# A change to a kernel

A Trainium2 kernel in raw Bass. Each change is traced through the code before it is run; then its result is given, and at the end why.

## The inputs

From the reference program:

~~~python
kernel_name = 'mk_xattn_ffn_d4_seqx_r8_612d60'
~~~

The reference program's inputs, by name, type and shape:

~~~text
x: float32 [8, 128, 128]
ctx_1024: float32 [8, 128, 128]
L0_xattn_wq_w: float32 [128, 128]
L0_xattn_wq_b: float32 [128]
L0_xattn_wk_w: float32 [128, 128]
L0_xattn_wk_b: float32 [128]
L0_xattn_wv_w: float32 [128, 128]
L0_xattn_wv_b: float32 [128]
L0_xattn_wo_w: float32 [128, 128]
L0_xattn_wo_b: float32 [128]
L0_ffn_Wg: float32 [128, 8]
L0_ffn_gamma: float32 [8, 128]
L0_ffn_beta: float32 [8, 128]
L0_ffn_W1: float32 [8, 128, 512]
L0_ffn_b1: float32 [8, 512]
L0_ffn_W2: float32 [8, 512, 128]
L0_ffn_b2: float32 [8, 128]
L1_xattn_Wk: float32 [128, 128]
L1_xattn_bk: float32 [128]
L1_xattn_Wv: float32 [128, 128]
L1_xattn_bv: float32 [128]
L1_xattn_Wq: float32 [16, 128, 128]
L1_xattn_bq: float32 [16, 128]
L1_xattn_Wo: float32 [2048, 128]
L1_xattn_bo: float32 [128]
L1_xattn_Wg: float32 [128, 512]
L1_xattn_bg: float32 [512]
L1_xattn_Wl: float32 [128, 512]
L1_xattn_bl: float32 [512]
L1_xattn_Wm: float32 [512, 128]
L1_xattn_bm: float32 [128]
L1_xattn_g1: float32 [128]
L1_xattn_b1: float32 [128]
L1_xattn_g2: float32 [128]
L1_xattn_b2: float32 [128]
L1_ffn_Wg: float32 [128, 16]
L1_ffn_bg: float32 [16]
L1_ffn_bias: float32 [16]
L1_ffn_W1: float32 [16, 128, 256]
L1_ffn_b1: float32 [16, 256]
L1_ffn_W2: float32 [16, 256, 128]
L1_ffn_b2: float32 [16, 128]
L2_xattn_Wq: float32 [128, 128]
L2_xattn_bq: float32 [128]
L2_xattn_Wk: float32 [128, 128]
L2_xattn_bk: float32 [128]
L2_xattn_Wv: float32 [128, 128]
L2_xattn_bv: float32 [128]
L2_xattn_Wo: float32 [128, 128]
L2_xattn_bo: float32 [128]
L2_ffn_router_w: float32 [8, 128]
L2_ffn_w_gate: float32 [8, 128, 512]
L2_ffn_w_up: float32 [8, 128, 512]
L2_ffn_w_down: float32 [8, 512, 128]
L3_xattn_w_sim: float32 [384]
L3_xattn_b_sim: float32 [1]
L3_xattn_W_qv: float32 [512, 128]
L3_xattn_b_qv: float32 [128]
L3_ffn_router_w: float32 [8, 128]
L3_ffn_router_b: float32 [8]
L3_ffn_w1: float32 [8, 128, 512]
L3_ffn_b1: float32 [8, 512]
L3_ffn_w2: float32 [8, 512, 128]
L3_ffn_b2: float32 [8, 128]
L3_ffn_gamma: float32 [128]
L3_ffn_beta: float32 [128]
~~~

## The kernel

This version passes the check below. Parts that the changes do not touch are left out, as marked.

~~~python
import concourse.bass as bass
from concourse import mybir
from contextlib import ExitStack
NB, P, D = 8, 128, 128
T = NB * P
H = 16
DH = D // H
E0, F0 = 8, 512
E1, F1 = 16, 256
E2, F2 = 8, 512
F3 = 512
FM = 512
# ... lines 13 to 17 left out
    at = 0
# ... lines 19 to 22 left out
_place(COLS, [("bq0", 1), ("bk0", 1), ("gamma0", E0), ("beta0", E0 + 1), ("b1_0", E0 * F0 // P),
              ("bk1", 1), ("bq1", H), ("bg1", FM // P), ("bl1", FM // P), ("b1_1", E1 * F1 // P),
              ("bq2", 1), ("bk2", 1), ("w1s", 1), ("w2s", 1), ("w3s", 1), ("b1_3", F3 // P)])
_place(ROWS, [("bv0", D), ("bo0", D), ("bv1", D), ("bo1", D), ("bm1", D), ("g1", D), ("be1", D),
# ... lines 27 to 37 left out
def pipelined(eng, order, groups, iterations, close):
    for stage, n, back in stages(order, groups, True, False):
        stage(0, n)
    close()
    if iterations > 1:
        with eng.Fori(1, iterations) as it:
            for stage, n, back in stages(order, groups, True, True):
                stage(it - back, n)
            close()
    for stage, n, back in stages(order, groups, False, True):
        stage(iterations - 1, n)
    close()
class Steps:
    def __init__(self, eng, sem):
        self.eng, self.sem, self.n = eng, sem, 0
# ... lines 53 to 60 left out
def build(nc, x_in, ctx_in, ctxT_in, cols_in, rows_in, sq_in, w0_in, w1q_in, w1o_in, w1m_in, w1_in,
# ... lines 62 to 69 left out
    with ctx:
        def sb(name, shape, dt=F32):
            return ctx.enter_context(nc.sbuf_tensor(name, shape, dt))
        def sem(name):
            return ctx.enter_context(nc.semaphore(name))
# ... lines 75 to 80 left out
        iv = sb("values_ctx", [P, NB, D])
        mv = sb("values_state", [P, NB, D])
        xm = iv
# ... lines 84 to 91 left out
        scratch = sb("scratch", [P, 10, 512])
        hT_all = sb("hidden", [P, 2, 4, 512])
        def part(at, **sizes):
            return scratch[:, at:at + 2, :].rearrange("p a (h t) -> p a h t", **sizes)
# ... lines 96 to 105 left out
        qmk = part(2, t=P)
        mva = part(4, t=D)
        heads = part(6, t=D)
        y_wide = scratch[:, 8, :]
        hT = hT_all
        normed = scratch[:, 4:8, :].rearrange("p (s a) t -> p s (a t)", s=2)
# ... lines 112 to 117 left out
        cw_wide = scratch[:, 0:4, :].rearrange("p (s a) t -> p s (a t)", s=2)
# ... lines 119 to 128 left out
        headsT_hi, headsT_lo, headsT_hi32 = h_hi[:, 4:6, :], h_lo[:, 4:6, :], h_hi32[:, 4:6, :]
        wq_hi = (in_hi[:, 1, :], w_hi[:, 1, :])
        wq_lo = (in_lo[:, 1, :], w_lo[:, 1, :])
        wo_hi = (w2_hi[:, :, :].rearrange("p a t -> p (a t)"), h_hi[:, 6:8, :].rearrange("p a t -> p (a t)"))
        wo_lo = (w2_lo[:, :, :].rearrange("p a t -> p (a t)"), h_lo[:, 6:8, :].rearrange("p a t -> p (a t)"))
        def head_part(pair, h):
            return pair[h // 8][:, h % 8 * D:(h % 8 + 1) * D]
        def head_group(raw, k):
            return raw[:, 8 * k:8 * k + 8, :].rearrange("p h d -> p (h d)")
# ... lines 138 to 144 stand in the diff
        mean_var = sb("mean_var", [P, NB, 2])
        var_eps = sb("var_eps", [P, NB])
        rstd = sb("rstd", [P, NB])
        neg_max = sb("neg_max", [P, 8, 4])
        neg_max8 = neg_max[:, :, :].rearrange("p (n a) i -> p n (a i)", a=2)
        UNITS = 2 * NB
        r_wide = sb("inverse_sums_wide", [P, 4, H, DH])
        r_spread = scratch[:, 8:10, :].rearrange("p a t -> p (a t)")
        out_copy = sb("att_unscaled", [D, 2, P])
# ... lines 154 to 180 left out
        def col(name, i=0, n=1):
            at = COLS[name][0] + i
            return cols[:, bass.ds(at, n)] if not isinstance(at, int) else cols[:, at:at + n]
# ... lines 184 to 198 left out
        bank = [banks[i // 2][:, i % 2, :] for i in range(8)]
# ... lines 200 to 217 left out
        dve_steps = sem("dve_steps")
# ... lines 219 to 231 left out
        values_copied = sem("values_copied")
# ... lines 233 to 242 left out
        v_ready = [sem("v_ready_plain"), sem("v_ready_pruned")]
        out_done = [sem("out_done_plain"), sem("out_done_pruned")]
        out_copied = [sem("out_copied_plain"), sem("out_copied_pruned")]
        sums_done = sem("sums_done")
        ranked_read = sem("ranked_read")
        kept_ready = sem("kept_ready")
        keptT_done = sem("keptT_done")
        v_kept_ready = sem("v_kept_ready")
        y_attn_done = sem("y_attn_done")
# ... lines 252 to 257 stand in the diff
        wide_probsT_ready = sem("wide_probsT_ready")
        qmk_ready = sem("qmk_ready")
        self_w_ready = sem("self_w_ready")
        mva_ready = sem("mva_ready")
        pv_done = sem("pv_done")
        heads_ready = sem("heads_ready")
        headsT_done = sem("headsT_done")
        headsT_ready = sem("headsT_ready")
        wo_done = sem("wo_done")
        router_done = sem("router_done")
# ... lines 268 to 342 left out
        class FFN:
            def __init__(self, experts, width, gated, first, bias, up_bias):
                self.E, self.FC, self.gated = experts, width // P, gated
                self.first, self.bias, self.up_bias = first, bias, up_bias
# ... lines 347 to 367 left out
        class Experts(FFN):
            def __init__(self, experts, width, gated, first, bias, before, cw_rows):
                super().__init__(experts, width, gated, first, bias, None)
# ... lines 371 to 535 left out
        def _(pool):
            st = Steps(pool, pool_steps)
            pool.memset(ident[:, :], 0.0).then_inc(st.sem, st.one())
            pool.memset(head_mask[:, :], 1.0).then_inc(st.sem, st.one())
            pool.memset(neg_half[:, :], -0.5).then_inc(st.sem, st.one())
            pool.memset(ones[:, :], 1.0).then_inc(st.sem, st.one())
# ... lines 542 to 545 left out
            pool.affine_select(out=ident[:, :], in_=ident[:, :], compare_op=ALU.not_equal,
# ... lines 547 to 574 left out
            def narrow_attention(prune):
                def spread_queries_keys(it, n):
# ... lines 577 to 582 left out
                    for masked, keys in ((k_mask_hi, in_hi), (k_mask_lo, in_lo)):
                        pool.tensor_tensor(masked[:, at, :, :],
                                           keys[:, 0, tok][:, None, :].broadcast_to([D, 4, P]),
                                           head_mask[:, :, None].broadcast_to([D, 4, P]), ALU.mult)\
                            .then_inc(st.sem, st.one())
                    if n % 8 == 0:
                        pool.wait_ge(queries_ready, 2 * prune + n // 8 + 1)
                    pool.tensor_copy(q_b_hi[:, at, :], qT[:, tok]).then_inc(st.sem, st.one())
                    pool.wait_ge(st.sem, st.n)
                    pool.tensor_tensor(q_b_lo[:, at, :], qT[:, tok], q_b_hi[:, at, :],
# ... lines 593 to 599 stand in the diff
                        pool.wait_ge(out_done[prune], n // 2 - 1)
                    four = [P, 4, 4, 32]
                    v_b = iv[:, n // 2, :].rearrange("p (j c) -> p j c", j=4)
                    pool.tensor_tensor(v_wide[:, n // 2 % 2, :, :].rearrange("p (j i) c -> p j i c", j=4),
                                       v_b[:, :, None, :].broadcast_to(four),
                                       slot_mask[:, None, :, :].broadcast_to(four), ALU.mult)\
                        .then_inc(v_ready[prune], 1)
                def widen(it, n):
                    pool.wait_ge(inverse_ready[prune], n + 1)
                    if prune and n >= 8:
# ... lines 610 to 614 left out
                def add_bias(it, n):
                    pool.tensor_tensor(x[:, :, :], x[:, :, :], row_b("bo2" if prune else "bo0"), ALU.add)\
                        .then_inc(x_bias_ready, 1)
                batches = range(0, UNITS, 2)
                if prune:
                    pipelined(pool, [(spread_queries_keys, batches, 0), (add_bias, (0,), 3),
# ... lines 621 to 623 left out
                else:
                    pipelined(pool, [(spread_queries_keys, batches, 0), (add_bias, (0,), 5),
# ... lines 626 to 689 left out
            def mlp_rows():
                pool.wait_ge(rows_wanted, 1)
                pool.sem_inc(rows_wanted, -1)
                pool.tensor_tensor(mv[:, :, :], xm[:, :, :], row_b("bm1"), ALU.add).then_inc(rows_added, 1)
                pool.tensor_tensor(x[:, :, :], x[:, :, :], row_b("be2"), ALU.add).then_inc(rows_added, 1)
# ... lines 695 to 703 left out
            def wide_attention():
                def self_products(it, n):
                    if n % 16 == 0:
                        pool.wait_ge(keys_ready, 3 + n // 16)
                    pool.wait_ge(qh_ready, n + 1)
                    tok = slice(n // 16 * 512, n // 16 * 512 + 512)
                    pool.tensor_tensor(scratch[:, 2 + n % 2, :], scratch[:, n % 2, :], qT[:, tok], ALU.mult)\
# ... lines 711 to 719 left out
                def add_row(it, n):
                    four = slice(0, 4) if n == 9 else slice(4, 8)
                    pool.tensor_tensor(xn[:, four, :], xn[:, four, :],
                                       row("bo1")[:, None, :].broadcast_to([P, 4, D]), ALU.add)\
# ... lines 724 to 742 left out
                pipelined(pool, [(lambda it, n: inverse_roots((0,)), (15,), 12), (self_values, range(32), 4),
# ... lines 744 to 761 left out
            pool.memset(scratch[:, 8:10, :], 0.0).then_inc(st.sem, st.one())
# ... lines 763 to 777 left out
        def _(act):
            st = Steps(act, act_steps)
            def evacuate_transposed(dst, also=(), split=False, at=0):
                for half in range(2):
# ... lines 782 to 784 left out
                    act.activation(dst[:, tokens], bank[at + half][:, :], ACT.Copy).then_inc(st.sem, st.one())
                    if split:
                        act.activation(in_hi[:, 0, tokens], bank[at + half][:, :], ACT.Copy)\
# ... lines 788 to 795 left out
            def enter_halves(f, begun=False):
                def take(half):
# ... lines 798 to 801 left out
                    act.activation(in_hi[:, 0, tokens], source, ACT.Copy).then_inc(st.sem, st.one())
                    act.activation(xnT[:, tokens], source, ACT.Copy).then_inc(st.sem, st.one())
# ... lines 804 to 809 left out
            def enter_narrow(prune):
                for half in range(2):
                    tokens = slice(half * 512, (half + 1) * 512)
                    act.wait_ge(keys_projected, 2 * prune + half + 1)
                    act.activation(in_hi[:, 0, tokens], bank[2 + half][:, :], ACT.Identity,
                                   bias=col("bk2" if prune else "bk0")).then_inc(keys_rounded, 1)
                for half in range(2):
# ... lines 817 to 819 left out
                    act.activation(xnT[:, tokens], bank[half][:, :], ACT.Copy).then_inc(feat_ready, 1)
            def narrow_attention(prune):
                def exps(it, n):
                    act.wait_ge(neg_max_ready[prune], n + 1)
                    for i in range(8):
                        h = 8 * (n % 2) + i
                        act.activation(prob[:, n // 2 % 2, h, :], b8(n % (2 if prune else 3))[:, i, :], ACT.Exp,
                                       bias=neg_max8[:, n % 4, i:i + 1],
                                       accum_out=z[:, n // 2 % 2, h:h + 1]).then_inc(exps_done[prune], 1)
                def copy_first(it, n):
                    act.wait_ge(first_turned[prune], n + 1)
                    h = 8 * (n % 2)
                    act.activation(probT_all[n // 4 % 2][:, n // 2 % 2, h:h + 4, :], b4(6), ACT.Copy)\
                        .then_inc(first_copied[prune], 1)
                if prune:
                    pipelined(act, [(exps, range(UNITS), 1), (copy_first, range(UNITS), 2)], UNITS, 1, st.close)
                else:
                    pipelined(act, [(exps, range(UNITS), 1)], UNITS, 1, st.close)
            def round_heads():
                act.wait_ge(w1_attn_loaded, 32)
                for raw, hi in ((wq1, wq_hi), (wo1, wo_hi)):
                    for k in range(2):
                        act.activation(hi[k], head_group(raw, k), ACT.Copy).then_inc(attn_rounded, 1)
            def evacuate_context_keys():
                for half in range(2):
                    act.wait_ge(projected_act, half + 1)
                    act.activation(kT[:, half * 512:(half + 1) * 512], bank[2 + half][:, :], ACT.Identity,
                                   bias=col("bk1")).then_inc(keys_ready, 1)
            def evacuate_state_keys(it, half):
                act.wait_ge(projected_act, half + 3)
                act.activation(qT[:, half * 512:(half + 1) * 512], bank[2 + half][:, :], ACT.Identity,
                               bias=col("bk1")).then_inc(keys_ready, 1)
            def take_tokens(it, half):
                act.wait_ge(transposed, 1)
                act.sem_inc(transposed, -1)
                tokens = slice(half * 512, (half + 1) * 512)
                act.activation(xnT[:, tokens], bank[4 + half][:, :], ACT.Copy).then_inc(feat_ready, 1)
# ... lines 857 to 862 stand in the diff
                        .then_inc(wide_probsT_ready, 1)
                def round_headsT(it, n):
                    act.wait_ge(headsT_done, n + 1)
                    act.activation(headsT_hi[:, n % 2, :], bank[5][:, :], ACT.Copy).then_inc(headsT_hi_ready, 1)
                def copy_sums(it, n):
                    act.wait_ge(wo_done, 1 + n // 16)
                    act.activation(y_wide, bank[6][:, :], ACT.Copy).then_inc(y_copied, 1)
                def exps(it, n):
                    act.wait_ge(wide_max_ready, n + 1)
                    for i in range(4):
                        act.activation(prob[:, 0, 4 * (n % 2) + i, :], b4(1 + n % 2)[:, i, :],
                                       ACT.Exp, bias=neg_max[:, n % 8, i:i + 1], scale=SC1,
                                       accum_out=z[:, 0, 4 * (n % 2) + i:4 * (n % 2) + i + 1])\
                            .then_inc(wide_probs_ready, 1)
                    act.activation(self_exp[:, n % 2, :], self_arg[:, n % 2, :], ACT.Exp)\
# ... lines 878 to 884 stand in the diff
                act.wait_ge(gap_ready, 1)
                act.sem_inc(gap_ready, -1)
                act.activation(gap_exp[:, :], gap[:, :], ACT.Exp).then_inc(gap_exp_ready, 1)
            def ffn(f, enter=True, begun=False):
                tokens_in = enter_halves(f, begun) if enter else None
                def hidden(i, n):
                    half, e = n % 2, 2 * i + n // 2
                    for fc in range(f.FC):
                        if tokens_in and isinstance(i, int) and i == 0 and (n, fc) == f.second_half_at():
# ... lines 894 to 896 left out
                        kw = {"bias": col(f.bias, e * f.FC + fc)} if f.bias else {}
# ... lines 898 to 903 left out
            def mixed(f):
                tokens_in = enter_halves(f)
                def first_layer(s, fc):
# ... lines 907 to 910 left out
                    kw = {"bias": col(f.bias, e * f.FC + fc)} if f.bias else {}
                    act.activation(h_full[:, j, :], bank[f.hidden_bank(s, fc)][:, :], f.first, **kw)\
                        .then_inc(first_ready, 1)
                def high_part(s, fc):
                    j = f.slot(s, fc)
                    act.wait_ge(weighted_ready, f.weighted_count(s, fc))
                    if f.gated:
                        act.activation(h_hi[:, j, :], bank[f.up_bank(s, fc)][:, :], ACT.Copy).then_inc(hi_ready, 1)
# ... lines 919 to 925 left out
                def round_first(e):
# ... lines 927 to 930 left out
                    act.activation(w_hi[:, e % 2, n], w_in[:, n], ACT.Copy).then_inc(w1_rounded, 1)
                def round_second(e):
# ... lines 933 to 937 left out
                    act.activation(w2_hi[:, e % 2, n], w_out[:, e % 2, n], ACT.Copy).then_inc(w2_rounded, 1)
                def copy_weights():
                    for half in range(2):
                        act.wait_ge(cw_turned, f.at["turned"] + half + 1)
                        act.activation(cwT[0:f.E, half * 512:(half + 1) * 512],
                                       bank[f.turned[half]][0:f.E, :], ACT.Copy).then_inc(cw_rows_ready, 1)
# ... lines 944 to 976 left out
                for half in range(2):
                    act.wait_ge(outputs_done, f.outputs_count(f.steps - 2 + half))
                    act.activation(y_feat[:, 4 * half:4 * half + 4, :], b4(f.sums[half]), ACT.Copy)\
# ... lines 980 to 983 left out
            for dst, half, at, done in ((xnT, 0, 4, feat_ready), (kT, 0, 6, feat_ready_dve),
# ... lines 985 to 987 left out
                act.activation(dst[:, half * 512:(half + 1) * 512], bank[at][:, :], ACT.Copy).then_inc(done, 1)
# ... lines 989 to 991 left out
            take_tokens(0, 0)
            evacuate_state_keys(0, 0)
# ... lines 994 to 1001 left out
            for g in range(2):
                act.wait_ge(x3_neg, 1)
                act.sem_inc(x3_neg, -1)
                for i in range(4):
                    b = 4 * g + i
                    act.activation(prob[:, 0, b, :], b4(g)[:, i, :], ACT.Exp,
                                   bias=neg_max[:, g, i:i + 1], accum_out=z[:, 0, b:b + 1])\
# ... lines 1009 to 1013 left out
            act.activation(batt2[:, :], batt[:, :], ACT.Exp, bias=bstat[:, 0:1],
# ... lines 1015 to 1019 left out
        def _(pe):
            def mm(o, l, rh, start=True, stop=True, **kw):
                return pe.matmul(o, l, rh, start=start, stop=stop, **kw)
            def transpose_half(half, src, at):
                pe.wait_ge(norm_tok_ready, 1)
                pe.sem_inc(norm_tok_ready, -1)
                for i in range(4):
                    t = pe.transpose(b4(at)[:, i, :], src[:, 4 * half + i, :], ident[:, :])
# ... lines 1028 to 1031 left out
            def project(weight, src, at, halves=(0, 1), done=projected):
                for half in halves:
                    mm(bank[at + half][:, :], weight, src[:, half * 512:(half + 1) * 512])\
                        .then_inc(done, 1)
            def project_tok(weight, src, at, halves=(0, 1)):
                for b in range(4 * halves[0], 4 * halves[-1] + 4):
                    m = mm(b4(at + b // 4)[:, b % 4, :], src[:, b * P:(b + 1) * P], weight)
                    if b % 4 == 3:
                        m.then_inc(projected, 1)
            def split_products(o, left, right, start, stop):
                mm(o, left(LOW), right(HIGH), start=start, stop=False)
                mm(o, left(HIGH), right(LOW), start=False, stop=False)
                return mm(o, left(HIGH), right(HIGH), start=False, stop=stop)
            def attention_output(prune, weight, half, at):
                pe.wait_ge(out_copied[prune], (2 if prune else 4) * (half + 1))
                for i in range(4):
                    b = 4 * half + i
                    m = mm(b4(at)[:, i, :], attT[:, b * P:(b + 1) * P], weight)
                m.then_inc(y_attn_done, 1)
            def narrow_attention(prune):
# ... lines 1052 to 1054 left out
                def scores(it, n):
# ... lines 1056 to 1058 left out
                    if n == 2 and not prune:
                        pe.wait_ge(values_copied, 2)
# ... lines 1061 to 1065 left out
                    for left, right in ((q_b_lo, k_mask_hi), (q_b_hi, k_mask_lo), (q_b_hi, k_mask_hi)):
                        for g in range(2):
                            p = slice(32 * (2 * (n % 2) + g), 32 * (2 * (n % 2) + g) + 32)
                            m = mm(banks[n % slots][:, g, :], left[p, at, :],
# ... lines 1070 to 1072 left out
                def turn(it, n):
# ... lines 1074 to 1078 left out
                    for part, done in ((0, first_turned), (1, second_turned)):
# ... lines 1080 to 1083 left out
                        for i in range(4):
                            t = pe.transpose(b4(6 + part)[:, i, :],
                                             prob[:, n // 2 % 2, 8 * (n % 2) + 4 * part + i, :], ident[:, :])
                        t.then_inc(done[prune], 1)
                def head_outputs(o, source, turned, at):
                    for i in range(4):
                        for j in range(4):
                            h = 4 * j + i
                            m = mm(o[32 * j:32 * j + 32, :], source[:, at, h, :], turned[:, at, h, :],
                                   start=(i == 0), stop=(i == 3))
                    return m
                def values(it, n):
                    pe.wait_ge(inverse_wide_ready[prune], n + 1)
                    pe.wait_ge(v_ready[prune], n // 2 + 1)
                    pe.wait_ge(second_copied[prune], n + 1)
                    at = n // 2 % 2
                    pe.transpose(bank[7][:, 256:256 + P],
                                 r_wide[:, n // 2 % 4, :, :].rearrange("p h d -> p (h d)"), ident[:, :])
                    head_outputs(bank[7][:, 0:P], v_wide, probT_all[0], at).then_inc(out_done[prune], 1)
# ... lines 1103 to 1109 stand in the diff
                        own = slice(32 * (i % 4), 32 * (i % 4) + 32)
                        m = mm(bank[4 + n // 4 % 2][own, 0:P], inverse_column(n, i),
                               prob[:, n // 2 % 2, 8 * (n % 2) + i, :],
                               start=(n % 4 == 0 and i < 4), stop=(n % 4 == 3 and i >= 4))
                    m.then_inc(sums_done, 1)
                def turn_kept(it, n):
                    pe.wait_ge(kept_ready, n // 4 + 1)
                    pe.transpose(bank[4 + n // 4 % 2][:, P:2 * P], kept[:, :], ident[:, :])\
                        .then_inc(keptT_done, 1)
                def values_kept(it, n):
# ... lines 1120 to 1124 left out
                    for at in range(2):
                        pe.transpose(out_bank[:, at * P:at * P + P],
                                     r_wide[:, n // 4 % 2 * 2 + at, :, :].rearrange("p h d -> p (h d)"), ident[:, :])
# ... lines 1128 to 1139 left out
                if prune:
                    pipelined(pe, [(scores, range(UNITS), 0), (rest_queries, (0,), 0),
# ... lines 1142 to 1145 left out
                else:
                    pipelined(pe, [(scores, range(UNITS), 0), (rest_queries, (0,), 0),
                                   (values, range(1, UNITS, 2), 3), (turn, range(UNITS), 2),
                                   (first_output, (0,), 17)], UNITS, 1, lambda: None)
            def wide_attention():
                def queries(it, n):
                    h, tokens = n % 16, slice(n // 16 * 512, n // 16 * 512 + 512)
                    if n % 16 == 0:
                        pe.wait_ge(input_ready, 1)
                        pe.sem_inc(input_ready, -1)
                    if n == 0:
                        pe.wait_ge(attn_split, 1)
                    elif n == 8:
                        pe.wait_ge(attn_split, 3)
                    split_products(bank[0][:, :], lambda part: head_part((wq_lo, wq_hi)[part], h),
                                   lambda part: (in_lo, in_hi)[part][:, 0, tokens], True, True)\
                        .then_inc(heads_q_done, 1)
                def turn_state(it, n):
                    transpose_half(1, xn, 5)
                def state_rest(it, n):
                    pe.wait_ge(feat_ready, 1)
                    pe.sem_inc(feat_ready, -1)
                    project(w("wk1"), xnT, 2, (1,), projected_act)
                    project_tok(w("wv1"), xnT, 4, (0,))
                    pe.wait_ge(keys_ready, 4)
                    project_tok(w("wv1"), xnT, 4, (1,))
# ... lines 1172 to 1182 stand in the diff
                        b = n // 16 * 4 + i
                        mm(b4(1 + n % 2)[:, i, :], qh[:, n % 2, i, :], kT[:, b * P:(b + 1) * P])
                def turn(it, n):
                    pe.wait_ge(wide_probs_ready, 5 * (n + 1))
                    if n == 20:
                        pe.wait_ge(y_read, 1)
                    for i in range(4):
                        t = pe.transpose(b4(3)[:, i, :], prob[:, 0, 4 * (n % 2) + i, :], ident[:, :])
                    t.then_inc(wide_probsT_done, 1)
                def values(it, n):
# ... lines 1193 to 1195 left out
                    for i in range(4):
                        m = mm(b4(4)[:, i, :], probT[:, 0, 4 * (n % 2) + i, :], iv[:, n // 16 * 4 + i, :])
                    m.then_inc(pv_done, 1)
                def turn_heads(it, n):
                    pe.wait_ge(heads_ready, 4 * (n + 1))
                    for i in range(4):
                        t = pe.transpose(b4(5)[:, i, :], heads[:, n % 2, i, :], ident[:, :])
# ... lines 1203 to 1215 left out
                    if h == H - 1:
                        m.then_inc(wo_done, 1)
                def turn_sums(it, n):
                    pe.wait_ge(y_copied, 1 + n // 16)
                    for i in range(4):
                        t = pe.transpose(b4(3)[:, i, :], y_wide[:, i * P:(i + 1) * P], ident[:, :])
                    t.then_inc(y_turned, 1)
                def enter_mlp(it, n):
                    pe.wait_ge(wide_max_ready, 32)
# ... lines 1225 to 1230 stand in the diff
                for b in range(NB):
                    m = mm(bank[at][:, b * experts:(b + 1) * experts], src[:, b * P:(b + 1) * P], weight)
                m.then_inc(router_done, 1)
            def turn_weights(experts):
                pe.wait_ge(cw_ready, 1)
                pe.sem_inc(cw_ready, -1)
                pe.wait_ge(logits_read, 1)
                pe.sem_inc(logits_read, -1)
                pe.wait_ge(y_free, 3)
                pe.sem_inc(y_free, -2)
                for b in range(NB):
                    t = pe.transpose(b4(4 + b // 4)[0:experts, b % 4, :], cw[:, b, 0:experts], ident[:, :])
                t.then_inc(cwT_done, 1)
            def bias_products(b2, experts):
# ... lines 1245 to 1249 left out
                for b in range(NB):
                    m = mm(b4(4 + b // 4)[:, b % 4, :], cwT[0:experts, b * P:(b + 1) * P], b2[0:experts, :])
                m.then_inc(bias_done, 1)
            def ffn(f, b2=None, source=None, router=None):
# ... lines 1254 to 1284 left out
                def output(i, n):
# ... lines 1286 to 1293 left out
                    for t in range(4):
                        tokens = slice(t * P, (t + 1) * P)
                        for fc in range(f.FC):
                            m = mm(b4(f.output_bank(n))[:, t, :], hT[:, half, fc, tokens], f.w2(sub, fc),
# ... lines 1298 to 1331 left out
            def mixed(f, b2, source, router):
# ... lines 1333 to 1373 left out
                def turn_weights():
# ... lines 1375 to 1378 left out
                    for half in range(2):
                        if f.gated and half == 1:
                            pe.wait_ge(outputs_read, f.read_count(0))
                        for i in range(4):
                            t = pe.transpose(b4(f.turned[half])[0:f.E, i, :], cw[:, 4 * half + i, 0:f.E],
                                             ident[:, :])
                        t.then_inc(cw_turned, 1)
                def plain_output(s):
# ... lines 1387 to 1400 left out
                    for t in range(4):
                        for fc in range(f.FC):
                            m = mm(b4(f.plain_banks[s])[:, t, :], h_full[:, f.slot(s, fc), t * P:(t + 1) * P],
                                   f.w2(sub, fc), start=(fc == 0), stop=(fc == f.FC - 1))
                    m.then_inc(outputs_done, 1)
                def output(s):
# ... lines 1407 to 1414 left out
                    if opening and b2:
                        pe.wait_ge(b2_loaded, 32)
                        mm(o, b2[0:f.E, :], cwT[0:f.E, half * 512:(half + 1) * 512], start=True, stop=False)
                        opening = False
                    for fc in range(f.FC):
                        w2 = slice(fc * D, (fc + 1) * D)
                        pe.wait_ge(hi_ready, f.hi_count(s, fc))
                        mm(o, w2_lo[:, e % 2, w2], h_hi[:, f.slot(s, fc), :], start=opening, stop=False)
                        opening = False
                        mm(o, w2_hi[:, e % 2, w2], h_hi[:, f.slot(s, fc), :], start=False, stop=False)
                    order = range(4) if f.gated else (1, 0)
                    for fc in order:
# ... lines 1427 to 1431 left out
                        m = mm(o, w2_hi[:, e % 2, w2], h_lo[:, f.slot(s, fc), :], start=False,
# ... lines 1433 to 1447 left out
                for half in range(2):
                    pe.wait_ge(sums_ready, f.at["sums"] + half + 1)
                    for i in range(4):
                        t = pe.transpose(b4(half)[:, i, :], y_feat[:, 4 * half + i, :], ident[:, :])
# ... lines 1452 to 1480 left out
            ffn(mlp1, None, iv)
# ... lines 1482 to 1497 left out
            for b in range(NB):
                m = mm(b4(b // 4)[:, b % 4, :], qT[:, b * P:(b + 1) * P], ctxT[:, b * P:(b + 1) * P])
                if b % 4 == 3:
                    m.then_inc(x3_sims, 1)
            for b in range(NB):
                m = mm(bank[2][:, b:b + 1], xnT[:, b * P:(b + 1) * P], col("w1s"))
            m.then_inc(x3_own, 1)
            pe.wait_ge(ctx_tok_loaded, 16)
            for g in range(2):
                pe.wait_ge(x3_prob, 1)
                pe.sem_inc(x3_prob, -1)
                for i in range(4):
                    t = pe.transpose(b4(4 + g)[:, i, :], prob[:, 0, 4 * g + i, :], ident[:, :])
# ... lines 1511 to 1513 left out
            pe.transpose(bank[3][0:NB, 0:P], m_sim[:, :], ident[:, :]).then_inc(x3_mT, 1)
            def project_features(banks, features):
                for b in range(NB):
                    t = slice(b * P, (b + 1) * P)
                    for i in features:
                        m = mm(b4(banks + b // 4)[:, b % 4, :], feats[i][:, t], w("wqv", i * D, D),
# ... lines 1520 to 1524 left out
            for g in range(2):
                pe.wait_ge(x3_te, 1)
                pe.sem_inc(x3_te, -1)
                for i in range(4):
                    m = mm(b4(6 + g)[:, i, :], ctx_tok[:, 4 * g + i, :], probT[:, 0, 4 * g + i, :])
# ... lines 1530 to 1532 left out
            pe.transpose(bank[3][:, 256:256 + NB], batt[:, :], ident[0:NB, 0:NB]).then_inc(x3_bT, 1)
            pe.wait_ge(x3_bTe, 1)
            pe.sem_inc(x3_bTe, -1)
            for b in range(NB):
                m = mm(bank[2][:, 16 + b:17 + b], xn[:, b, :], batt_col[:, b:b + 1])
# ... lines 1538 to 1545 left out
        def _(dve):
            st = Steps(dve, dve_steps)
            def norm_stats(half, src, eps):
# ... lines 1549 to 1557 left out
                dve.tensor_scalar(var_eps[:, four], mean_var[:, four, 1], eps, None, ALU.add)\
# ... lines 1559 to 1561 left out
            def norm_apply(half, src, dst, give=None, gamma=None, shift=None, meanwhile=None):
# ... lines 1563 to 1573 left out
                for b in batches:
                    if gamma:
                        dve.scalar_tensor_tensor(dst[:, b, :], src[:, b, :], rstd[:, b:b + 1], shift(b),
                                                 ALU.mult, ALU.add).then_inc(st.sem, st.one())
# ... lines 1578 to 1591 left out
            def add_row_to_x(name):
                dve.tensor_tensor(x[:, :, :], x[:, :, :], row_b(name), ALU.add).then_inc(st.sem, st.one())
# ... lines 1594 to 1596 left out
            def copy_queries(prune, half):
                dve.wait_ge(projected, 1)
                dve.sem_inc(projected, -1)
                dve.tensor_scalar(qT[:, half * 512:(half + 1) * 512], bank[6 + half][:, :],
                                  col("bq2" if prune else "bq0"), SC0, ALU.add, ALU.mult)\
                    .then_inc(queries_ready, 1)
            def split_keys(prune):
                for half in range(2):
                    tokens = slice(half * 512, (half + 1) * 512)
                    dve.wait_ge(keys_rounded, 2 * prune + half + 1)
                    dve.scalar_tensor_tensor(in_lo[:, 0, tokens], bank[2 + half][:, :],
                                             col("bk2" if prune else "bk0"), in_hi[:, 0, tokens],
                                             ALU.add, ALU.subtract).then_inc(keys_split, 1)
            def copy_values(dst, at, bias, done=None):
                for half in range(2):
                    dve.wait_ge(projected, 1)
                    dve.sem_inc(projected, -1)
                    token, count = (done, 1) if done else (st.sem, st.one())
                    dve.tensor_tensor(dst[:, 4 * half:4 * half + 4, :], b4(at + half),
                                      row(bias)[:, None, :].broadcast_to([P, 4, D]), ALU.add)\
                        .then_inc(token, count)
            def attention_output(half, at):
# ... lines 1619 to 1624 left out
                dve.tensor_tensor(part, part, b4(at), ALU.add).then_inc(st.sem, st.one())
                norm_stats(half, x, 1e-5)
            def narrow_attention(prune):
                def maxima(it, n):
# ... lines 1629 to 1651 left out
                def scale_out(it, n):
                    dve.wait_ge(out_done[prune], n // 2 + 1)
                    at = n // 2 % 2
                    dve.tensor_copy(out_copy[:, at, :], bank[7][:, 0:P]).then_inc(st.sem, st.one())
                    dve.wait_ge(st.sem, st.n)
                    dve.tensor_tensor(attT[:, n // 2 * P:n // 2 * P + P], out_copy[:, at, :],
                                      bank[7][:, 256:256 + P], ALU.mult).then_inc(out_copied[prune], 1)
                def scale_kept(it, n):
                    dve.wait_ge(out_done[prune], n // 4 + 1)
                    out_bank = bank[4 + n // 4 % 2]
                    both = out_copy[:, :, :].rearrange("p b t -> p (b t)")
# ... lines 1663 to 1706 left out
                if prune:
                    pipelined(dve, [(pad, (0,), 0), (inverse_sums, range(UNITS), 2), (maxima, range(UNITS), 0),
                                    (rest_queries, (0,), 0), (copy_second, range(UNITS), 2),
                                    (keep_values, last, 4), (first_output, (0,), 19), (scale_kept, last, 5),
                                    (rank_first, last, 2),
                                    (rank_second, last, 3)], UNITS, 1, st.close)
                else:
                    pipelined(dve, [(inverse_sums, range(UNITS), 2), (maxima, range(UNITS), 0),
                                    (rest_queries, (0,), 0), (scale_out, range(1, UNITS, 2), 3),
                                    (copy_both, range(UNITS), 2), (first_output, (0,), 17)], UNITS, 1, st.close)
# ... lines 1717 to 1726 stand in the diff
                        dve.sem_inc(projected, -1)
                        dve.tensor_tensor(mv[:, 4 * half:4 * half + 4, :], b4(4 + half),
                                          row("bv1")[:, None, :].broadcast_to([P, 4, D]), ALU.add)\
                            .then_inc(state_values_ready, 1)
                def second_tokens(it, n):
                    split_input(1)
                def low_headsT(it, n):
                    dve.wait_ge(headsT_hi_ready, n + 1)
# ... lines 1735 to 1744 stand in the diff
                    dve.tensor_scalar(neg_max[:, n % 8, :], m, -SC1, None, ALU.mult).then_inc(st.sem, st.one())
                    dve.wait_ge(st.sem, st.n)
                    dve.scalar_tensor_tensor(self_arg[:, n % 2, :], own, SC1, neg_max[:, n % 8, :],
                                             ALU.mult, ALU.add).then_inc(wide_max_ready, 1)
                def weights(it, n):
                    dve.wait_ge(wide_probs_ready, 5 * (n + 1))
                    four = slice(4 * (n % 2), 4 * (n % 2) + 4)
                    total, inv = z[:, 1, four], r[:, 0, 4 * (n % 4):4 * (n % 4) + 4]
                    dve.tensor_tensor(total, z[:, 0, four], self_exp[:, n % 2, :], ALU.add)\
# ... lines 1754 to 1759 left out
                def heads_out(it, n):
                    dve.wait_ge(mva_ready, n + 1)
                    dve.wait_ge(pv_done, n + 1)
                    for i in range(4):
                        dve.scalar_tensor_tensor(heads[:, n % 2, i, :], b4(4)[:, i, :],
                                                 r[:, 0, 4 * (n % 4) + i:4 * (n % 4) + i + 1],
                                                 mva[:, n % 2, i, :], ALU.mult, ALU.add)\
                            .then_inc(heads_ready, 1)
                def residual(it, n):
# ... lines 1769 to 1773 left out
                    dve.tensor_tensor(att[:, four, :], xn[:, four, :], b4(3), ALU.add).then_inc(y_read, 1)
# ... lines 1775 to 1780 left out
                def variance(it, n):
# ... lines 1782 to 1785 left out
                    dve.tensor_scalar(var_eps[:, 0:4], mean_var[:, 0:4, 1], 1e-6, None, ALU.add)\
# ... lines 1787 to 1792 left out
                def scale(it, b):
                    dve.wait_ge(st.sem, st.n)
                    if b == 0:
                        dve.wait_ge(rstd_ready, 1)
                        dve.sem_inc(rstd_ready, -1)
                    for i in (b, b + 1):
                        dve.scalar_tensor_tensor(xm[:, i, :], att[:, i, :], rstd[:, i:i + 1], row("be1"),
                                                 ALU.mult, ALU.add).then_inc(st.sem, st.one())
                    if b == 2:
                        dve.wait_ge(st.sem, st.n)
# ... lines 1803 to 1809 stand in the diff
                                (scale, (0, 2), 30)], 32, 1, st.close)
            def route(experts, biases, give=(), at=7):
                dve.wait_ge(router_done, 1)
                dve.sem_inc(router_done, -1)
                lg = logits[:, :, 0:experts]
                dve.tensor_copy(lg, bank[at][:, 0:NB * experts].rearrange("p (b e) -> p b e", b=NB))\
                    .then_inc(st.sem, st.one())
                dve.wait_ge(st.sem, st.n)
                dve.sem_inc(logits_read, 1)
                for bias in biases:
                    dve.wait_ge(st.sem, st.n)
                    dve.tensor_tensor(lg, lg, row(bias)[:, None, :].broadcast_to([P, NB, experts]), ALU.add)\
# ... lines 1822 to 1837 left out
                dve.tensor_scalar(w_a[:, :], gap_exp[:, :], 1.0, None, ALU.add).then_inc(st.sem, st.one())
# ... lines 1839 to 1854 left out
                dve.tensor_tensor(cw[:, :, 0:experts], cw[:, :, 0:experts], cw_b[:, :, 0:experts], ALU.add)\
# ... lines 1856 to 1868 left out
            def add_biases():
                dve.wait_ge(bias_done, 1)
                dve.sem_inc(bias_done, -1)
                for half in range(2):
                    part = x[:, 4 * half:4 * half + 4, :]
                    dve.tensor_tensor(part, part, b4(4 + half), ALU.add).then_inc(st.sem, st.one())
# ... lines 1875 to 1882 left out
            def scaled_input(e, sub, halves=(0, 1)):
                for half in halves:
                    tokens = slice(half * 512, (half + 1) * 512)
                    for part in (in_hi, normed):
                        dve.tensor_scalar(part[:, sub, tokens], kT[:, tokens], col("gamma0", e),
                                          col("beta0", e), ALU.mult, ALU.add).then_inc(st.sem, st.one())
# ... lines 1889 to 1891 left out
            def ffn(f, finish, between={}, before_last=None):
                def gate(half, fc):
# ... lines 1894 to 1896 left out
                    dve.scalar_tensor_tensor(h, up, col(f.up_bias, fc), h, ALU.add, ALU.mult)\
# ... lines 1898 to 1922 left out
            def combine(e, n, ps):
                for t in range(4):
                    b = 4 * (n % 2) + t
                    dve.scalar_tensor_tensor(x[:, b, :], ps[:, t, :], cw[:, b, bass.ds(e, 1)],
                                             x[:, b, :], ALU.mult, ALU.add).then_inc(st.sem, st.one())
            def mixed(f, biases):
# ... lines 1929 to 1933 left out
                def weigh(s, fc):
# ... lines 1935 to 1940 left out
                    else:
# ... lines 1942 to 1945 left out
                        dve.scalar_tensor_tensor(h if fc == 0 else source, source, col(f.bias, e * f.FC + fc),
                                                 cw_wide[:, e % 2, half * 512:(half + 1) * 512],
                                                 ALU.add, ALU.mult).then_inc(weighted_ready, 1)
# ... lines 1949 to 1987 left out
            def add_sums(half):
# ... lines 1989 to 1991 left out
                dve.tensor_tensor(x[:, f_half, :], x[:, f_half, :], b4(half), ALU.add)\
                    .then_inc(st.sem, st.one())
                dve.wait_ge(st.sem, st.n)
            def residual_into(dst):
                def finish(e, n, ps):
                    part = dst[:, 4 * n:4 * n + 4, :]
                    dve.tensor_tensor(part, part, ps, ALU.add).then_inc(st.sem, st.one())
# ... lines 1999 to 2007 left out
            copy_values(iv, 4, "bv0", values_copied)
# ... lines 2009 to 2021 left out
            def weights0():
                route(E0, [], give=[cw_ready])
                dve.tensor_tensor(cw_sum[:, :], w_a[:, :], w_b[:, :], ALU.add).then_inc(st.sem, st.one())
                dve.wait_ge(st.sem, st.n)
                for b in range(NB):
                    dve.scalar_tensor_tensor(x[:, b, :], xn[:, b, :], cw_sum[:, b:b + 1], x[:, b, :],
                                             ALU.mult, ALU.add).then_inc(st.sem, st.one())
                dve.wait_ge(st.sem, st.n)
            def last_half():
                add_biases()
                norm_stats(0, x, 1e-5)
            ffn(ffn0, combine, {0: weights0, 2: lambda: copy_weights(E0)}, last_half)
            dve.wait_ge(input_ready, 2)
            dve.sem_inc(input_ready, -2)
            norm_apply(0, x, xn, norm_tok_ready)
# ... lines 2037 to 2043 stand in the diff
            def first_block_norm(gate):
                norm_stats(0, mv, 1e-6)
                gate(1, 0)
                def gates():
                    gate(1, 1)
                    gate(1, 2)
                norm_apply(0, mv, x, None, "g2", x_of, gates)
                gate(1, 3)
                norm_stats(0, x, 1e-5)
# ... lines 2053 to 2069 left out
            copy_values(iv, 4, "bv2", values_copied)
# ... lines 2071 to 2080 left out
            def add_features(banks):
                dve.wait_ge(st.sem, st.n)
                for half in range(2):
# ... lines 2084 to 2086 left out
                    dve.tensor_tensor(part, part, b4(banks + half), ALU.add).then_inc(st.sem, st.one())
# ... lines 2088 to 2092 left out
            dve.tensor_scalar(qT[:, :], xnT[:, :], col("w3s"), col("w2s"), ALU.mult, ALU.add)\
# ... lines 2094 to 2118 left out
            dve.tensor_tensor(m_sim[:, :], m_sim[:, :], bank[2][:, 0:NB], ALU.add)\
                .then_inc(st.sem, st.one())
            dve.wait_ge(st.sem, st.n)
            dve.tensor_scalar(m_sim[:, :], m_sim[:, :], row("bsim"), None, ALU.add)\
# ... lines 2123 to 2173 left out
            dve.tensor_tensor(mv[:, :, :], xn[:, :, :], row_b("b2_3"), ALU.add).then_inc(st.sem, st.one())
# ... lines 2175 to 2232 left out
~~~

## The check

Each version is built for the chip and then run in the instruction-level simulator with its race detector on. The run must end, and the outputs must be finite and agree with the reference within bounds. A version can fail by a data race, a semaphore race, a deadlock, NaN or inf, wrong values, a read of memory that it has not written, or a refusal by the build. The simulator fills memory that was never written with NaN and refuses most reads of bytes that still belong to an earlier tile.

## Change 1, to the kernel above

~~~diff
--- before.py
+++ after.py
@@ -138,7 +138,7 @@
         b2_0 = sb("b2_0", [E0, D])
         b2_1 = sb("b2_1", [E1, D])
         ident = sb("identity", [P, P])
-        ones = sb("ones", [P, 1])
+        ones = sb("ones", [P, 32])
         neg_half = sb("neg_half", [P, NB])
         expert_no = sb("expert_number", [P, E1])
         stats = sb("stats", [P, NB, 6])
@@ -252,6 +252,8 @@
         heads_q_done = sem("heads_q_done")
         qh_ready = sem("qh_ready")
         wide_scores_done = sem("wide_scores_done")
+        self_rows_done = sem("self_rows_done")
+        self_rows_copied = sem("self_rows_copied")
         wide_max_ready = sem("wide_max_ready")
         wide_probs_ready = sem("wide_probs_ready")
         wide_probsT_done = sem("wide_probsT_done")
@@ -593,7 +595,7 @@
                                        ALU.subtract).then_inc(qk_ready[prune], 1)
                 def spread_values(it, n):
                     if n % 8 == 0:
-                        pool.wait_ge(values_copied, 2 * prune + n // 8 + 1)
+                        pool.wait_ge(values_copied, 4 * prune + n // 8 + 1)
                     if prune and n >= 4:
                         pool.wait_ge(v_kept_ready, n // 4)
                     elif n >= 4:
@@ -857,6 +859,13 @@
                 act.activation(in_hi[:, 0, tokens], bank[4 + half][:, :], ACT.Copy)\
                     .then_inc(input_hi_ready, 1)
             def wide_attention():
+                def queries(it, n):
+                    act.wait_ge(heads_q_done, n + 1)
+                    act.activation(scratch[:, n % 2, :], bank[0][:, :], ACT.Identity, bias=col("bq1", n % 16))\
+                        .then_inc(qh_ready, 1)
+                def copy_self(it, n):
+                    act.wait_ge(self_rows_done, n + 1)
+                    act.activation(out_copy[:, n % 2, :], bank[7][:, 0:P], ACT.Copy).then_inc(self_rows_copied, 1)
                 def copy_probsT(it, n):
                     act.wait_ge(wide_probsT_done, n + 1)
                     act.activation(probT[:, 0, 4 * (n % 2):4 * (n % 2) + 4, :], b4(3), ACT.Copy)\
@@ -878,7 +887,8 @@
                         .then_inc(wide_probs_ready, 1)
                 def enter_mlp(it, n):
                     enter_halves(mlp1)
-                pipelined(act, [(take_tokens, (1,), 0), (evacuate_state_keys, (1,), 0), (enter_mlp, (0,), 35),
+                pipelined(act, [(queries, range(32), 0), (take_tokens, (1,), 0),
+                                (enter_mlp, (0,), 35), (copy_self, range(32), 1), (evacuate_state_keys, (1,), 0),
                                 (round_headsT, range(32), 5), (copy_probsT, range(32), 3),
                                 (exps, range(32), 2), (copy_sums, (15, 31), 6)], 32, 1, st.close)
             def router_exp():
@@ -1103,7 +1113,7 @@
                 def column_sums(it, n):
                     pe.wait_ge(inverse_ready[prune], n + 1)
                     if n == 0:
-                        pe.wait_ge(values_copied, 4)
+                        pe.wait_ge(values_copied, 6)
                     elif n % 4 == 0 and n >= 8:
                         pe.wait_ge(out_copied[prune], n // 4 - 1)
                     for i in range(8):
@@ -1172,11 +1182,16 @@
                 def self_scores(it, n):
                     if n > 0:
                         pe.wait_ge(wide_max_ready, n)
+                    else:
+                        pe.wait_ge(values_copied, 4)
                     pe.wait_ge(qmk_ready, n + 1)
                     for i in range(4):
-                        at = 4 * (n % 2) + i
-                        m = mm(bank[7][:, at:at + 1], qmk[:, n % 2, i, :], ones[:, :])
-                    m.then_inc(wide_scores_done, 1)
+                        m = mm(bank[7][32 * i:32 * i + 32, 0:P], ones[:, :], qmk[:, n % 2, i, :])
+                    m.then_inc(self_rows_done, 1)
+                def turn_self(it, n):
+                    pe.wait_ge(self_rows_copied, n + 1)
+                    pe.transpose(bank[7][:, 256:256 + P], out_copy[:, n % 2, :], ident[:, :])\
+                        .then_inc(wide_scores_done, 1)
                 def scores(it, n):
                     pe.wait_ge(qh_ready, n + 1)
                     for i in range(4):
@@ -1225,6 +1240,7 @@
                     transpose_half(0, iv, mlp1.entry_bank(0))
                 pipelined(pe, [(queries, range(32), 0), (turn_state, (0,), 0), (self_scores, range(32), 1),
                                (output, range(32), 6), (turn_heads, range(32), 4), (values, range(32), 3),
+                               (turn_self, range(32), 1),
                                (turn_sums, (15, 31), 7), (turn, range(32), 2), (scores, range(32), 0),
                                (state_rest, (0,), 1), (enter_mlp, (0,), 34)], 32, 1, lambda: None)
             def route(weight, experts, src, at=7):
@@ -1717,10 +1733,6 @@
             def mlp_norm(half, *args):
                 norm_half(half, att, xm, 1e-6, norm_tok_ready, "g1", lambda b: row("be1"), *args)
             def wide_attention():
-                def queries(it, n):
-                    dve.wait_ge(heads_q_done, n + 1)
-                    dve.tensor_scalar(scratch[:, n % 2, :], bank[0][:, :], col("bq1", n % 16), None, ALU.add)\
-                        .then_inc(qh_ready, 1)
                 def state_values(it, n):
                     for half in range(2):
                         dve.wait_ge(projected, 1)
@@ -1735,10 +1747,11 @@
                     dve.tensor_tensor(headsT_lo[:, n % 2, :], bank[5][:, :], headsT_hi32[:, n % 2, :],
                                       ALU.subtract).then_inc(headsT_ready, 1)
                 def maxima(it, n):
-                    dve.wait_ge(wide_scores_done, n + 1)
-                    own = bank[7][:, 4 * (n % 2):4 * (n % 2) + 4]
+                    dve.wait_ge(self_rows_done, n + 1)
+                    own = bank[7][:, 256:256 + P:32]
                     m = row_max[:, n % 2, :]
                     dve.tensor_reduce(m, b4(1 + n % 2), X_AX, ALU.max).then_inc(st.sem, st.one())
+                    dve.wait_ge(wide_scores_done, n + 1)
                     dve.wait_ge(st.sem, st.n)
                     dve.tensor_tensor(m, m, own, ALU.max).then_inc(st.sem, st.one())
                     dve.wait_ge(st.sem, st.n)
@@ -1803,7 +1816,7 @@
                         dve.sem_inc(norm_tok_ready, 1)
                 st.close()
                 pipelined(dve, [(low_headsT, range(32), 5), (heads_out, range(32), 4), (weights, range(32), 3),
-                                (queries, range(32), 0), (state_values, (0,), 2), (maxima, range(32), 1),
+                                (state_values, (0,), 2), (maxima, range(32), 1),
                                 (second_tokens, (0,), 2), (residual, (15, 31), 7),
                                 (lambda it, n: split_input(0), (0,), 37),
                                 (statistics, (0, 2), 23), (variance, (0,), 26), (centre, (0, 2), 27),
@@ -2037,7 +2050,7 @@
             norm_stats(1, x, 1e-5)
             split_input(0)
             norm_apply(1, x, xn, norm_tok_ready)
-            copy_values(iv, 6, "bv1")
+            copy_values(iv, 6, "bv1", values_copied)
             wide_attention()
             mlp_norm(1)
             dve.sem_inc(rows_wanted, 1)
~~~

### Trace

1. Hunks in order.
- `ones` grows from [P,1] to [P,32].
- `self_rows_done` and `self_rows_copied` are new semaphores.
- Pool `spread_values` waits for `4 * prune + n // 8 + 1`.
- ACT gains `queries` (bank 0 to scratch 0/1) and `copy_self` (bank 7 cols 0:128 to `out_copy`). `evacuate_state_keys` moves behind `copy_self`.
- PE `column_sums` waits for 6. `self_scores` writes four 32-row strips of bank 7, and a new `turn_self` writes bank 7 cols 256:384.
- DVE loses `queries`. `maxima` waits on `self_rows_done`, then on `wide_scores_done`, and `own` becomes a stepped slice.
- `copy_values(iv, 6, "bv1", values_copied)` now counts on `values_copied`.

2. Counts of `values_copied`. bv0 gives 1, 2; bv1 gives 3, 4; bv2 gives 5, 6. The non-prune waits are 1, 2 (`n // 8 + 1`) and 2 in `scores`, all met by bv0. The prune waits are 5 and 6, and `column_sums` waits for 6. `self_scores(0)` waits for 4. All increments come from DVE in order, and nothing printed clears the semaphore. The numbers fit. Waits in left-out lines cannot be checked.

3. Shapes. `mm(bank[7][32*i:32*i+32, 0:P], ones, qmk[:, n%2, i, :])` has K=128, M=32, N=128, with output [32,128] starting at partition 0/32/64/96. Each row holds the sum over d for every token. The strips lie in separate quadrants, so each start flag clears only its own. After the copy and transpose, token t of batch slot i is at column 256+32i. `256:256+P:32` gives 256, 288, 320, 352, that is four columns, matching `m` [P,4]. The values are those the old columns held. `out_copy` is [128,2,128] F32, and `ones` is filled by `memset(ones[:, :], 1.0)` over the new width. The growth is 124 bytes a partition. DVE reads `own` with only one PSUM tensor input in each instruction: `m` and `neg_max` are SBUF.

4. Bank 7 turn-taking, n=0, 1, 31. Could PE write while ACT or DVE reads? `self_scores(0)` waits `values_copied` 4, so DVE has finished reading banks 6 and 7. `copy_self(0)` waits `self_rows_done` 1. `turn_self(0)` waits `self_rows_copied` 1, so ACT has finished. DVE touches bank 7 only after `wide_scores_done` 1. `self_scores(1)` waits `wide_max_ready` 1, raised by the last reader of `own`. For n=31 it waits for 31, and `enter_mlp` waits for 32. Between strips and transpose, PE works on banks 4, 5 and 6. No overlap remains.

5. Does `self_rows_done` cover the scores that `maxima` reduces? `scores(n)` is in PE tick n and `self_scores(n)` in tick n+1. The Trainium skill states that matmuls complete in program order, so `self_rows_done` n+1 implies banks 1/2 hold scores(n). `scores(n+2)` follows `turn(n)` in its tick, which waits `wide_probs_ready` 5(n+1), hence exps(n) and maxima(n).

6. ACT `queries`. It overwrites scratch n%2 after `heads_q_done` n+1. PE queries(n), tick n, comes after scores(n-2) and after self_scores(n-2), which waited `qmk_ready` n-1; Pool therefore finished its read. Bank 0: PE queries(n) follows scores(n-1), which waited `qh_ready` n. Activation Identity with a [P,1] bias from PSUM to SBUF is legal, and ACT already reads `cols` for "bk1".

7. What did the removed DVE block order? `qh_ready` 1 formerly meant DVE had passed `copy_values`.
- Bank 1 is now written by scores(0) possibly earlier. PE queries(0) still waits `input_ready`, whose raise is left out but appears to be `split_input(0)`. Only `norm_apply(1, ...)` and `copy_values` follow that on DVE, and printed operands of these use SBUF and banks 6 and 7.
- `iv` must be complete before PE `values(0)` in tick 3. The wait for 4 in self_scores(0), earlier on PE, supplies this.
- `state_rest` in tick 1 writes banks 3, 4 and 5, also after that wait.
- Bank 2 for scores(1) was read by ACT `evacuate_state_keys(0, 0)`, before ACT's queries, so `qh_ready` covers it. `kT` is covered the same way.

8. DVE buffers that might have leaned on the removed `heads_q_done` wait. `headsT_lo` n%2: low_headsT(n) needs turn_heads(n), which follows output(n-2) in PE tick n+4. `heads`: heads_out(n) waits `pv_done` n+1, in PE tick n+3, after turn_heads(n-2) in tick n+2. `self_arg`: maxima(n) follows weights(n-2) in DVE tick n+1, which waits for exps(n-2). `z`: exps(n+2) needs maxima(n+2), behind weights(n) on DVE. Each has its own order.

9. `out_copy`. copy_self(n) writes slot n%2 after self_scores(n) in tick n+1, while turn_self(n-2) was in tick n-1. The first narrow attention's DVE uses precede `values_copied` 4. The pruned attention's DVE writes follow maxima(31), which waited `wide_scores_done` 32.

10. Deadlock, tick 1. ACT: queries(1), take_tokens(1), copy_self(0), evacuate(1). PE: queries(1), self_scores(0), turn_self(0), scores(1), state_rest. `take_tokens` needs turn_state from tick 0. `copy_self` needs self_scores(0), which needs `qmk_ready` 1, which needs `keys_ready` 3 (already given) and `qh_ready` 1. `evacuate` needs the wk1 projection in state_rest, which lies after turn_self(0), already served. The second part of state_rest waits `keys_ready` 4, which evacuate gives. This closes only because evacuate stands behind `copy_self`, as it does.

11. Middle tick t=22. PE: queries(22), self_scores(21), output(16), turn_heads(18), values(19), turn_self(21), turn_sums(15), turn(20), scores(22).
- turn_heads(18) needs DVE heads_out(18), ahead of maxima(21). DVE first needs round_headsT(17) from ACT, which sits behind copy_self(21), needing only self_scores(21).
- values(19) needs copy_probsT(19), also reachable on ACT then.
- turn(20) waits `y_read` 1, from DVE residual(15), behind maxima(21), which needs turn_self(21). That transpose is ahead of turn(20) on PE.
- exps(20) needs maxima(20), from the tick before.

12. Tail. In tick 32 self_scores(31), copy_self(31), turn_self(31) and maxima(31) run as in step 11. Tick 34 `enter_mlp` has `wide_max_ready` 32. The order of ACT `enter_mlp` before `round_headsT` is kept.

13. Weighing. No fault was met. The riskiest new access is PE's first strip write into bank 7, now that `qh_ready` no longer comes from DVE; `pe.wait_ge(values_copied, 4)` closes it. The remaining doubt lies in left-out lines: other waits on `values_copied`, other uses of `ones`, and where `input_ready` is raised. The forecast is a pass.

Verdict before the run: it passes the check (chance of passing: 84 in 100).

### Result

The version passed the check.

## Why change 1 passed

A near version failed with a data race:

~~~text
PsumBankConflict: PSUM bank conflict (core 0): PE WRITE(banks3) and the earlier DVE READ(banks3) both use PSUM bank 7, partitions 0-31, and nothing orders them: the earlier instruction is DVE instruction #353 and engine PE is only synchronized with DVE instructions through #351.
Prior Instruction I-8342 : DVE TensorTensor out=[dt.float32@values_ctx_set+512:[[1024, 128], [1, 512]]] in=[dt.float32@banks3_set+512:[[1024, 128], [1, 512]], dt.float32@rows_set+256:[[1953, 128], [0, 4], [1, 128]]] op=AluOpType.add  update:S[dve_steps]++1
[cut]
~~~

From that version to this one:

~~~diff
--- before.py
+++ after.py
@@ -596,5 +596,5 @@
                 def spread_values(it, n):
                     if n % 8 == 0:
-                        pool.wait_ge(values_copied, 2 * prune + n // 8 + 1)
+                        pool.wait_ge(values_copied, 4 * prune + n // 8 + 1)
                     if prune and n >= 4:
                         pool.wait_ge(v_kept_ready, n // 4)
@@ -888,6 +888,6 @@
                 def enter_mlp(it, n):
                     enter_halves(mlp1)
-                pipelined(act, [(take_tokens, (1,), 0), (evacuate_state_keys, (1,), 0), (enter_mlp, (0,), 35),
-                                (queries, range(32), 0), (copy_self, range(32), 1),
+                pipelined(act, [(queries, range(32), 0), (take_tokens, (1,), 0),
+                                (enter_mlp, (0,), 35), (copy_self, range(32), 1), (evacuate_state_keys, (1,), 0),
                                 (round_headsT, range(32), 5), (copy_probsT, range(32), 3),
                                 (exps, range(32), 2), (copy_sums, (15, 31), 6)], 32, 1, st.close)
@@ -1114,5 +1114,5 @@
                     pe.wait_ge(inverse_ready[prune], n + 1)
                     if n == 0:
-                        pe.wait_ge(values_copied, 4)
+                        pe.wait_ge(values_copied, 6)
                     elif n % 4 == 0 and n >= 8:
                         pe.wait_ge(out_copied[prune], n // 4 - 1)
@@ -1183,4 +1183,6 @@
                     if n > 0:
                         pe.wait_ge(wide_max_ready, n)
+                    else:
+                        pe.wait_ge(values_copied, 4)
                     pe.wait_ge(qmk_ready, n + 1)
                     for i in range(4):
@@ -2049,5 +2051,5 @@
             split_input(0)
             norm_apply(1, x, xn, norm_tok_ready)
-            copy_values(iv, 6, "bv1")
+            copy_values(iv, 6, "bv1", values_copied)
             wide_attention()
             mlp_norm(1)
~~~

The delicate place is PE's first write into bank 7 inside `wide_attention`. Just before it, DVE's `copy_values(iv, 6, "bv1", values_copied)` reads banks 6 and 7. While the bias add `queries` ran on DVE, `qh_ready` came from DVE after that copy, so PE inherited the order from its own `qh_ready` wait in `scores(0)`, one tick earlier, and again through Pool's `qmk_ready`. With `queries` on ACT, `qh_ready` says nothing about that copy. What holds now is the else branch of `self_scores`: `pe.wait_ge(values_copied, 4)`, where bv0 supplied 1 and 2 and bv1 supplies 3 and 4.

The near version still had `copy_values(iv, 6, "bv1")`, counting on `dve_steps`, and no such else branch. Its message shows this: DVE instruction #353, a TensorTensor into `values_ctx` from `banks3_set+512` with a broadcast row, updating `dve_steps`, is the second-half copy reading bank 7, while PE is synchronized only through #351. The PE instruction is cut; likely it is the first strip matmul of `self_scores`.

The rule is the message's: same bank and partitions, two engines, nothing ordering them. The PSUM page likewise calls for a guard by bank and quadrant. Since the counter now gains two for bv1, the later waits move as well: `4 * prune + n // 8 + 1` gives 5 and 6, and `column_sums` waits for 6.

The trace in hindsight. The forecast was right. Step 7 decided it, with step 4: the removed DVE block had carried the order behind `copy_values`, and `pe.wait_ge(values_copied, 4)` restores it for bank 7. The near run confirms that this access needed that wait. Recounted: bv0 1, 2; bv1 3, 4; bv2 5, 6; the columns 256, 288, 320, 352; growth 31 floats, 124 bytes. Step 7 rested on an unseen raise of `input_ready`, and step 2 on no unseen wait on `values_copied`; the pass settles both for the simulator only. On the chip: not run.

To carry over. When an instruction that signals a semaphore moves to another engine, list what the old engine had finished before signalling, and find what now orders each PSUM bank and buffer, adding a wait where nothing does; if an existing counter gains increments, recount every later wait on it.
